# A change to a kernel

A Trainium2 kernel in raw Bass. Each change is traced through the code before it is run; then its result is given, and at the end why.

## The inputs

From the reference program:

~~~python
kernel_name = 'mk_xattn_ffn_d2_seqx_r4_fc6c06'
~~~

The reference program's inputs, by name, type and shape:

~~~text
x: float32 [128, 128, 256]
ctx_1024: float32 [128, 128, 256]
mask_1x1xSxS2_ik1: int32 [1, 1, 128, 128]
L0_xattn_w_q: float32 [256, 256]
L0_xattn_b_q: float32 [256]
L0_xattn_w_k: float32 [256, 256]
L0_xattn_b_k: float32 [256]
L0_xattn_w_v: float32 [256, 256]
L0_xattn_b_v: float32 [256]
L0_xattn_w_o: float32 [256, 256]
L0_xattn_b_o: float32 [256]
L0_ffn_Wg: float32 [256, 8]
L0_ffn_bg: float32 [8]
L0_ffn_W1: float32 [8, 256, 1024]
L0_ffn_b1: float32 [8, 1024]
L0_ffn_W2: float32 [8, 1024, 256]
L0_ffn_b2: float32 [8, 256]
L1_xattn_Wv: float32 [16, 16]
L1_xattn_Wk: float32 [16, 16]
L1_xattn_Wq: float32 [16, 16]
L1_xattn_Wo: float32 [256, 256]
L1_xattn_bo: float32 [256]
L1_ffn_W_fc: float32 [1024, 256]
L1_ffn_W_proj: float32 [256, 1024]
~~~

## The kernel

This version passes the check below. Parts that the changes do not touch are left out, as marked.

~~~python
from contextlib import ExitStack
import numpy as np
import concourse.bass as bass
from concourse import mybir
F32 = mybir.dt.float32
F16 = mybir.dt.float16
BF16 = mybir.dt.bfloat16
I32 = mybir.dt.int32
U32 = mybir.dt.uint32
ALU = mybir.AluOpType
ACT = mybir.ActivationFunctionType
AX = mybir.AxisListType
P = 128
S = 128
D = 256
KB = D // P
HEADS = 16
DK = D // HEADS
PAIR = 2
QB = HEADS // 2
EXP = 8
HID = 1024
HB = HID // P
EPS = 1e-5
LN_X, CTX_X, W_X, QK_X, Y_X, H_X = 10, 6, 8, 6, 6, 6
# ... lines 26 to 28 left out
PARTS = 3
CHUNKS = 4
CH = 4
# ... lines 32 to 34 left out
KEPT = 3e38
LOOP = 4
NOT_TURNED = 3
CUT_BY_MIN, CUT_BY_PRODUCT = (1,), (3,)
def p2(e):
    return float(2.0 ** e)
class Unit:
    def __init__(self, base, off):
        self.base, self.off = base, off
        self.slot, self.slot4 = off % 2, off % 4
        self.static = isinstance(base, int)
        self.no = base * LOOP + off
        self.turn = base * (LOOP // 2) + off // 2
# ... lines 48 to 52 left out
    def __init__(self, sem, per=1):
        self.sem, self.per = sem, per
    def wait(self, eng, unit, k=None):
        k = self.per if k is None else k
        v = unit.no * self.per + k
        if unit.static and v <= 0:
            return
        eng.wait_ge(self.sem, v)
class DmaSig:
    def __init__(self, sems, n=1):
        self.sems, self.n = sems, n
    def inc(self, dma, unit):
        dma.then_inc(self.sems[unit.slot], 16)
    def wait(self, eng, unit):
        if unit.static and unit.no < 0:
            return
        eng.wait_ge(self.sems[unit.slot], (unit.turn + 1) * (16 * self.n))
def settle(eng, ticks):
    eng.sem_inc(ticks, 1)
def run_steps(eng, tasks, count, depth, then=None, then_depth=0, start=0):
# ... lines 73 to 84 left out
    def __init__(self, users, count):
        self.users, self.count = users, count
        self.at = {u[0]: i for i, u in enumerate(users)}
# ... lines 88 to 97 left out
class Kit:
    def __init__(self, nc, ctx, stage, whole=None):
        self.nc, self.ctx, self.stage, self.whole, self.sems = nc, ctx, stage, whole or self, []
    def sb(self, name, shape, dt):
        return self.ctx.enter_context(self.nc.sbuf_tensor(f"{self.stage}_{name}", shape, dt))
    def ps(self, name, banks=1):
        return self.ctx.enter_context(self.nc.psum_tensor(f"{self.stage}_{name}", [P, 512 * banks], F32))
    def sem(self, name):
        self.whole.sems.append(self.nc.alloc_semaphore(name=f"{self.stage}_{name}"))
        return self.whole.sems[-1]
# ... lines 108 to 127 left out
    c = {"ident": k.sb("ident", [P, P], F32), "identb": k.sb("identb", [P, P], BF16),
         "ident16": k.sb("ident16", [P, P], F16)}
# ... lines 130 to 151 left out
        out[name] = tuple(k.sb(f"{name}_{x}", [P, n_in // P, n_out], F16) for x in ("hi", "lo"))
# ... lines 153 to 155 left out
def prepare_weights(kk, c, out, mats, rows, lifted=None):
    loads, turned, plain, biases, parts_of, raws = [], [], [], [], {}, {}
    bank = [kk.ps(f"prep_ps{i}") for i in range(2)]
    for name, w, tr in mats:
        r, n = w.shape
        hi, lo = out[name]
# ... lines 162 to 180 left out
    s_ld, s_t, s_hi, s_lo, s_row, s_clear, s_lift = (
        kk.sem(f"prep_{x}") for x in ("ld", "t", "hi", "lo", "row", "clear", "lift"))
    if lifted:
        column, kept, given, total = (kk.sb(f"lift_{x}", [P, KB], F32) for x in ("bq", "bk", "u", "sum"))
        s_col = kk.sem("prep_col")
    def jobs():
        for n, (blocks, hi, lo, x, _) in enumerate(turned):
            yield bank[n % 2][:, 0:len(blocks) * P], hi, lo, x, n + 1
        for src, hi, lo, x in plain + biases:
            yield src, hi, lo, x, 0
    count = len(turned) + len(plain) + len(biases)
    def sync(sp):
        for to, src in loads:
            sp.dma_start(to, src).then_inc(s_ld, 16)
        if lifted:
            for to, b in zip((column, kept), lifted[1:]):
                sp.dma_start(to[:, :].unsqueeze(2), b.rearrange("o (b p) -> p b o", p=P),
                             allow_slow_non_contiguous=True).then_inc(s_col, 16)
# ... lines 199 to 230 left out
        for n, (blocks, hi, lo, _, name) in enumerate(turned):
# ... lines 232 to 238 left out
    def scalar(act):
        act.wait_ge(s_ld, 16 * len(loads))
        for src, hi, lo, x, t in jobs():
            if t:
                act.wait_ge(s_t, t)
            act.activation(hi, src, ACT.Copy, scale=p2(x)).then_inc(s_hi, 1)
    def vector(v):
        if lifted:
            lift(v)
        v.wait_ge(s_ld, 16 * len(loads))
        for n, (src, hi, lo, x, t) in enumerate(jobs()):
            v.wait_ge(s_hi, n + 1)
            v.scalar_tensor_tensor(out=lo, in0=src, scalar=p2(x), in1=hi, op0=ALU.mult,
                                   op1=ALU.subtract).then_inc(s_lo, 1)
    return {"sync": sync, "tensor": tensor, "scalar": scalar, "vector": vector}, clear_rows, place_rows, (s_lo, count)
def output_bias(kk, w, io, ready):
    column, given = kk.sb("bv_column", [P, KB, 1], F32), kk.sb("bo_rows", [P, D], F32)
    wide = kk.sb("bv_wide", [P, KB, P], F32)
    hi, lo = kk.sb("bv_hi", [P, KB, P], F16), kk.sb("bv_lo", [P, KB, P], F16)
    bank = kk.ps("bv_ps")
    s_ld, s_v, s_pe = (kk.sem(f"bv_{x}") for x in ("ld", "v", "pe"))
    def sync(sp):
        sp.dma_start(column[:, :, :], io["L0_xattn_b_v"].rearrange("o (b p) -> p b o", p=P),
                     allow_slow_non_contiguous=True).then_inc(s_ld, 16)
        sp.dma_start(given[:, :], io["L0_xattn_b_o"].to_broadcast([P, D])).then_inc(s_ld, 16)
    def tensor(pe):
        s_lo, count = ready
        pe.wait_ge(s_lo, count)
        pe.wait_ge(s_v, 3)
        for kb in range(KB):
            m = three_passes(pe, bank[:, 0:D], hi[:, kb, :], lo[:, kb, :], w["wo"][0][:, kb, :], w["wo"][1][:, kb, :],
                             kb == 0, kb == KB - 1)
        m.then_inc(s_pe, 1)
# ... lines 272 to 280 left out
        v.scalar_tensor_tensor(out=w["bo_b"][:, :], in0=bank[:, 0:D], scalar=p2(-Y_X - W_X), in1=given[:, :],
                               op0=ALU.mult, op1=ALU.add)
    return {"sync": sync}, {"tensor": tensor, "vector": vector}
class Norm:
    def __init__(self, k, name, c, ticks_v, ticks_g, valid, products=2, xn=None):
        self.c, self.ticks_v, self.ticks_g, self.valid = c, ticks_v, ticks_g, valid
# ... lines 287 to 294 left out
        made = xn or [k.sb(f"{name}_xn{i}", [P, PAIR, D], F32) for i in range(products)]
# ... lines 296 to 366 left out
def v4(t):
    return t.rearrange("p (b n) -> p b n", b=KB)
def attention(nc, k0, c, w, io, n_seq, first, split_ahead=None, halves=None, then=None, lent=None):
    units = n_seq // PAIR
    NP = 4
    DEPTH = 12
# ... lines 373 to 376 left out
    with ExitStack() as ctx:
# ... lines 378 to 403 left out
        md = [nc.dram_tensor(f"max_scratch{int(first)}{i}", (PARTS * HEADS, PAIR * S), F16, kind="Internal").ap()
# ... lines 405 to 421 left out
        s_q, s_k, s_v, s_qh, s_ql, s_kh, s_kl, s_ve = (g(n) for n in "s_q s_k s_v s_qh s_ql s_kh s_kl s_vev".split())
# ... lines 423 to 435 left out
        read = {"y0": (s_yn, 1), "y1": (s_yn, 2), "t_y": (s_yl, 1), "o": (s_x1, 1), "t_max": (s_mte, 1),
                "t_x": (s_xl, 1), "q": (s_ql, 1), "k": (s_kl, 1), "v": (s_ve, 1),
                "t_c": (s_cl, 1)}
# ... lines 439 to 449 left out
        def follow(engine, eng):
            return not first and dict(then=more[engine](eng), then_depth=NEXT_DEPTH, start=NEXT_START[engine]) or {}
        def leaving(name, eng):
            task = more[name](eng)
            return DEPTH, lambda u: task(u.no - units + DEPTH)
# ... lines 455 to 459 left out
            def go(u):
                if with_min:
                    s_e.wait(eng, u, n + 1)
                else:
                    s_x[n].wait(eng, u)
                keep, op = (w["keep_min"], ALU.min) if with_min else (w["keep"], ALU.mult)
                p_n = pt[n][:, :, :]
                eng.tensor_tensor(p_n, p_n, keep[:, :].unsqueeze(1).to_broadcast([P, HB2, S]), op).then_inc(s_cut[n].sem, 1)
# ... lines 468 to 473 left out
        with nc.Block() as block:
            @block.sync
            def _(sp):
# ... lines 477 to 532 left out
                def stack_k(u):
                    if u.static and u.no < len(kS):
                        sp.wait_ge(s_fill, len(m3) + 2 * (u.no + 1))
                    if not first:
                        s_st.wait(sp, u.back(4))
                        for hh in range(2):
                            to = kS[u.slot4][64 * hh:64 * hh + 3 * DK, :, :]
# ... lines 540 to 550 left out
                def place_max(u):
                    d_m.wait(sp, u)
                    for hh in range(2):
                        src = md[u.slot].rearrange("(i h b) n -> h i b n", i=PARTS, h=2)[hh]
                        at = 64 * hh + 3 * DK
                        d_mp.inc(sp.dma_start(qS[u.slot4][at:at + PARTS, :, :], src), u)
                if first:
                    tasks = [(5, place_max), (3, stack_k), (2, store_q), (9, store_x1), (0, load_x), (4, store_ct),
                             (4, store_max), (9, store_h), (0, load_c), (2, store_k), (2, stack_q)]
                else:
                    tasks = [(6, load_c), (5, store_max), (3, stack_q), (10, store_x1), (8, load_r), (5, place_max),
                             (2, store_q), (12, store_h), (0, load_xT), (2, stack_k)]
                run_steps(sp, tasks + ([(0, ahead), (5, keep_ahead), leaving("sync", sp)] if first else []), units, DEPTH, **follow("sync", sp))
                if more:
                    more["sync_end"](sp)
                for s in range(2):
                    end = Unit(0, units - 2 + s)
                    d_x1.wait(sp, end)
                    d_h.wait(sp, end)
                    if first:
                        d_ct.wait(sp, end)
            @block.gpsimd
            def _(p):
# ... lines 574 to 584 left out
                def maxima(u):
# ... lines 586 to 603 left out
                def ctx_as_v(u):
# ... lines 605 to 607 left out
                    p.tensor_copy(vx[u.slot4][:, :, :, 0:DK],
                                  cin[u.slot][:, :, :].rearrange("p a (h d) -> p a h d", d=DK)).then_inc(s_ve.sem, 1)
                def norm0(u):
# ... lines 611 to 616 left out
                def bias_x(u):
# ... lines 618 to 620 left out
                    p.tensor_tensor(x, x, w["bo_b"][:, :].unsqueeze(1).to_broadcast([P, PAIR, D]),
                                    ALU.add).then_inc(s_xb.sem, 1)
                def rstd1(u):
                    ln1.rstd(p, u)
                    ln1.shift(p, u)
                def rows1(u):
                    d_h.wait(p, u.back(2))
                    ln1.split_rows(p, u, hr[u.slot], s_hrh, s_hr)
                def low_ahead(u):
                    for n in split_ahead.due(u):
                        split_ahead.low(p, n)
                if first:
                    tasks = [(6, bias_x), (8, maxima), (5, norm0), (12, rstd1), (12, rows1), (7, low_ahead)]
                else:
                    tasks = [(10, rstd1), (6, cut(p, 3)), (11, rows1), (5, ctx_as_v), (3, maxima)]
                run_steps(p, tasks, units, DEPTH, **follow("gpsimd", p))
            @block.tensor
            def _(pe):
                ident = c["ident"][:, :]
                def free(name, u):
                    bank_of[name].wait(pe, name, u)
                def t_x(u):
                    ln0.s_xn.wait(pe, u)
                    free("t_x", u)
                    transpose_pair(pe, ring["t_x"], ln0.xn[u.slot], ident).then_inc(s_tx.sem, 1)
                def t_c(u):
                    d_c.wait(pe, u)
                    free("t_c", u)
                    transpose_pair(pe, ring["t_c"], cin[u.slot], ident).then_inc(s_tc.sem, 1)
# ... lines 650 to 711 left out
                    def go(u):
                        s_mx.wait(pe, u, n)
                        mask_tiles(score_bank, w["mask"], w["mask_x"])
# ... lines 715 to 738 left out
                    def go(u):
                        s_e.wait(pe, u, n)
                        mask_tiles(score_t_bank, w["maskT"], w["maskT_x"])
# ... lines 742 to 764 left out
                    def go(u):
                        s_ye.wait(pe, u, a + 1)
                        free(f"y{a}", u)
                        for ch in range(CHUNKS):
                            at = slice(ch * P, (ch + 1) * P)
                            m = pe.transpose(ring[f"y{a}"][:, at], yE[u.slot][:, a, at], ident)
                        m.then_inc(s_yt.sem, 1)
# ... lines 772 to 798 left out
                    def go(u):
                        after.wait(act, u)
                        for f, ago in freed:
                            f.wait(act, u.back(ago))
                        act.activation(slot_of(dst, u)[:, 0, :, :], v4(src), ACT.Copy, scale=scale,
                                       bias=bias).then_inc(done.sem, 1)
# ... lines 805 to 843 left out
                    def go(u):
                        s_e.wait(act, u, n + 1)
                        act.activation(pt[n][:, :, :], pt[n][:, :, :], ACT.Exp, scale=-1.0).then_inc(s_x[n].sem, 1)
                    return go
                def copy_y(a):
                    def go(u):
                        s_av.wait(act, u, 2 * (a + 1))
                        s_yt.wait(act, u.back(2), a + 1)
                        act.activation(yE[u.slot][:, a, :], av_bank[:, :], ACT.Copy).then_inc(s_ye.sem, 1)
# ... lines 853 to 876 left out
                    def go(u):
                        after.wait(v, u)
                        for f, ago in freed:
                            f.wait(v, u.back(ago))
                        v.scalar_tensor_tensor(out=slot_of(dst, u)[:, w0 + 1, :, :], in0=v4(src), scalar=scale,
                                               in1=slot_of(dst, u)[:, w0, :, :], op0=ALU.mult,
                                               op1=ALU.subtract).then_inc(done.sem, 1)
# ... lines 884 to 921 left out
                    def go(u):
                        s_s.wait(v, u, n + 1)
                        if n == 0:
                            s_m3.wait(v, u.back(2))
                        to = mx[u.slot][:, a, :].rearrange("p (h g j) -> p h g j", h=2, g=2)[:, :, g4, :]
                        v.tensor_reduce(to, score_bank[:, :].rearrange("p (h j n) -> p h j n", h=2, j=CH), AX.X,
                                        ALU.max).then_inc(s_mx.sem, 1)
# ... lines 929 to 949 left out
def gate_products(pe, bank, w, c, hT, sequences=PAIR):
    hi, lo = w["wg"]
    for a in range(sequences):
        out = bank[:, a * EXP:(a + 1) * EXP]
        at = slice(a * S, (a + 1) * S)
# ... lines 955 to 965 left out
    for name, to in (("L1_ffn_W_fc", "wfr"), ("L1_ffn_W_proj", "wpr")):
        rows, cols = io[name].shape
# ... lines 968 to 972 left out
LENT_BLOCKS = [("w1", 2), ("w1", 3), ("w1", 0), ("w1", 1), ("w1", 5), ("w1", 6), ("w1", 4), ("w2", 0), ("w2", 4), ("w2", 8),
# ... lines 974 to 980 left out
        rows = slice(j % 2 * HB // 2, (j % 2 + 1) * HB // 2)
# ... lines 982 to 984 left out
    def __init__(self, io, region, halves, sems):
        self.sources, self.halves = expert_sources(io), halves
        self.raw = [region[:, i * HID:(i + 1) * HID] for i in range(AHEAD)]
        self.staged = [region[:, (AHEAD + i) * HID:(AHEAD + i + 1) * HID].bitcast(F16) for i in range(AHEAD)]
        self.split = io["split"]
        self.s_ld, self.s_hi, self.s_scaled, self.s_lo, self.s_kept = sems
# ... lines 991 to 1000 left out
        both = t.rearrange("p (b t n) -> p b t n", b=HB // 2, t=2)
# ... lines 1002 to 1005 left out
    def load(self, sp, n):
        if n >= AHEAD:
            sp.wait_ge(self.s_lo, n - AHEAD + 1)
        sp.dma_start(self.view(n), self.sources[n]).then_inc(self.s_ld[n % AHEAD], 16)
    def high(self, act, n):
        act.wait_ge(self.s_ld[n % AHEAD], 16 * (n // AHEAD + 1))
        if n >= SPLIT_AHEAD + AHEAD:
            act.wait_ge(self.s_kept[n % AHEAD], 16 * ((n - SPLIT_AHEAD) // AHEAD))
        hi = self.parts(n)[0]
        act.activation(hi, self.raw_as(n, hi), ACT.Copy, scale=p2(W_X)).then_inc(self.s_hi, 1)
# ... lines 1016 to 1018 left out
        act.activation(raw, raw, ACT.Copy, scale=p2(W_X)).then_inc(self.s_scaled, 1)
    def low(self, g, n):
        g.wait_ge(self.s_scaled, n + 1)
        hi, lo = self.parts(n)
        g.tensor_tensor(lo, self.raw_as(n, hi), hi, ALU.subtract).then_inc(self.s_lo, 1)
# ... lines 1024 to 1031 left out
    arena = k.sb("experts", [P, 2 * EXP * HID + EXP * HB * 2 * D], F16)
# ... lines 1033 to 1038 left out
            "b1": k.sb("b1T", [P, EXP * HB], F32), "idx": k.sb("idx", [1, n_seq // PAIR + 1, 8], U32)}
# ... lines 1040 to 1056 left out
def passage(k, bank, before, c, w, late, io, idx_d, split_ahead, n_seq):
    units = n_seq // PAIR
# ... lines 1059 to 1110 left out
    def tensor(pe):
        def go(step):
            if step == 4:
                before["scores"].wait(pe, last)
                pe.wait_ge(s_h, 16)
                gate_products(pe, bank[0], late, c, h0, 1).then_inc(s_gp, 1)
                pe.wait_ge(s_b, 16)
                pe.transpose(bank[1][:, 0:EXP * HB], b1r, c["ident"][0:EXP * HB, 0:EXP * HB]).then_inc(s_t, 1)
        return go
    def vector(v):
        def go(step):
            if step == 4:
                v.wait_ge(s_gp, 1)
                v.tensor_scalar(logits, bank[0][:, 0:EXP], p2(-LN_X - W_X), None, ALU.mult).then_inc(s_gv, 1)
# ... lines 1125 to 1129 left out
                v.tensor_copy(w["b1"][:, :], bank[1][:, 0:EXP * HB])
# ... lines 1131 to 1137 left out
    return {"sync": sync, "tensor": tensor, "vector": vector, "sync_end": sync_end}
def read_experts(nc, eng, idx, row, cols):
    at = idx[0:1, bass.ds(row, 1), cols].rearrange("p o n -> p (o n)")
# ... lines 1141 to 1147 stand in the diff
        k = Kit(nc, ctx, f"{k0.stage}_loop", k0.whole)
        two = lambda name, shape, dt: [k.sb(f"{name}{i}", shape, dt) for i in range(2)]
        hT = two("moe_h", [P, 2, KB, PAIR * S], F16)
# ... lines 1151 to 1163 left out
        NB = 3
        hid_bank = [k.ps(f"hid{i}") for i in range(NB)]
        def hid(u, n):
# ... lines 1167 to 1172 stand in the diff
        s_g, s_gl, s_g8, s_gates = k.sig("m_g"), k.sig("m_gl"), k.sig("m_g8", PAIR), k.sig("m_gates", 5)
        d_h, d_x, d_o, d_xr = k.dsig("m_h"), k.dsig("m_x"), k.dsig("m_o"), k.dsig("m_xr")
        xt = two("moe_xt", [P, 2, KB, PAIR * S], F16)
        d_tr, d_ts = k.dsig("m_tr"), k.dsig("m_ts")
        turned = units - NOT_TURNED
        d_ks = k.dsig("m_ks", 6)
        ln = Norm(k, "ln0b", c, k.sem("ticks_v"), k.sem("ticks_g"), late["valid"], products=1)
# ... lines 1180 to 1183 left out
        w["b2"] = k.sb("b2", [P, EXP * D], F32)[:, :]
# ... lines 1185 to 1191 left out
        with nc.Block() as block:
            @block.sync
            def _(sp):
                def load(u):
                    s_m1.wait(sp, u.back(2))
                    d_h.inc(columns_in(sp, hT[u.slot][:, :, :, :], io["h"][u.no]), u)
                    if u.no == 0:
                        sp.dma_start(w["b2"], io["L0_ffn_b2"].rearrange("(o e) d -> o (e d)", o=1).to_broadcast([P, EXP * D])
                                     ).then_inc(s_b2, 16)
                    s_x2.wait(sp, u.back(2))
                    d_x.inc(sp.dma_start(x1[u.slot][:, :, :], x1v[u.no]), u)
# ... lines 1203 to 1212 left out
                def load_turned(u):
                    n, at = divmod(u.no - units // 2, 3)
                    if n in range(4) and not at:
# ... lines 1216 to 1218 left out
                        to, src = (late["wf"], io["wfr"]) if n < 2 else (late["wp"], io["wpr"])
                        sp.dma_start(to[n % 2], src[n % 2], transpose=True).then_inc(s_late, 16)
                def store_rows(u):
                    s_xr.wait(sp, u)
                    d_xr.inc(rows_out(sp, io["xn"][u.no], xr[u.slot][:, :, :, :]), u)
                def store(u):
                    s_xb.wait(sp, u)
                    d_o.inc(sp.dma_start(x2v[u.no], x2[u.slot][:, :, :]), u)
                def stack_k(u):
                    hi, lo = io["ct"][u.no][0], io["ct"][u.no][1]
                    for hh in range(2):
                        for i, part in enumerate((hi, lo, hi)):
                            src = part.rearrange("(b h d) n -> h d b n", h=2, d=DK)[hh]
                            d_ks.inc(sp.dma_start(io["ks"][u.no][hh, i * DK:(i + 1) * DK], src), u)
                def turn(u):
                    if u.no < turned:
                        d_xr.wait(sp, u)
                        d_ts.wait(sp, u.back(2))
                        d_tr.inc(columns_in(sp, xt[u.slot][:, :, :, :], io["xn"][u.no]), u)
                def store_turned(u):
                    if u.no < turned:
# ... lines 1240 to 1247 stand in the diff
                    d_ls.wait(sp, Unit(0, len(pieces) - 2 + s))
                    d_ks.wait(sp, Unit(0, units - 2 + s))
                    d_ts.wait(sp, Unit(0, turned - 2 + s))
            @block.gpsimd
            def _(g):
                def gates(u):
# ... lines 1254 to 1257 left out
                    g.tensor_tensor(gd[s][:, :], g8[s][:, :, 1], g8[s][:, :, 0], ALU.subtract).then_inc(s_gates.sem, 1)
# ... lines 1259 to 1261 left out
                    g.tensor_scalar(gs[s][:, :], ge[s][:, :], 1.0, p2(H_X + W_X), ALU.add, ALU.mult).then_inc(s_gates.sem, 1)
# ... lines 1263 to 1265 left out
                    g.tensor_tensor(gate[s][:, :, 1], gate[s][:, :, 0], ge[s][:, :], ALU.mult).then_inc(s_gates.sem, 1)
                def factors(u):
                    ln.rstd(g, u)
                    ln.shift(g, u)
                def rows(u):
                    d_xr.wait(g, u.back(2))
                    ln.split_rows(g, u, xr[u.slot], s_xrh, s_xr)
                def bias(u):
                    x = x2[u.slot][:, :, :]
                    g.tensor_tensor(x, x, late["bo_b"][:, :].unsqueeze(1).to_broadcast([P, PAIR, D]),
                                    ALU.add).then_inc(s_xb.sem, 1)
                def halves(u):
# ... lines 1278 to 1281 left out
                    g.tensor_scalar(lw[:, :], lw[:, :], p2(W_X), None, ALU.mult).then_inc(s_lx.sem, 1)
                    s_lx.wait(g, u)
# ... lines 1284 to 1290 stand in the diff
                def read(u):
                    values = read_experts(nc, pe, w["idx"], u.no, slice(0, 6))
# ... lines 1293 to 1316 left out
                def down(n, table):
                    a, ex, half = n // 4, n // 2 % 2, n % 2
                    def go(u):
# ... lines 1320 to 1324 left out
                        for j in range(4):
                            row = w["w2"][:, bass.ds(e, 1), 4 * half + j, :, :].rearrange("p o t n -> p (o t n)")
                            pe.matmul(o[:, :], hh[n % NH][:, j, :], row, start=half == 0 and j == 0, stop=False,
                                      skip_group_check=True)
                            m = pe.matmul(o[:, 0:D], hl[n % NH][:, j, :], row[:, 0:D], start=False,
                                          stop=half == 1 and j == 3, skip_group_check=True)
                        m.then_inc(s_m2.sem, 1)
                    return go
                def gate_logits(u):
                    d_h.wait(pe, u)
                    s_gl.wait(pe, u.back(1))
                    gate_products(pe, gate_bank, late, c, hT[u.slot]).then_inc(s_g.sem, 1)
                tasks = [(1, read), (2, read_last), (1, gate_logits)]
# ... lines 1338 to 1343 stand in the diff
                e_now = {}
                def read(u):
                    e_now.update(enumerate(read_experts(nc, act, w["idx"], u.no, slice(2, 6))))
                def gelu(n):
                    a, ex, half = n // 4, n // 2 % 2, n % 2
                    def go(u):
# ... lines 1350 to 1352 left out
                        for j in range(4):
                            i = act.activation(hf[n % NF][:, j, :], hid(u, n)[:, j * S:(j + 1) * S], ACT.Gelu,
                                               bias=w["b1"][:, bass.ds(e * HB + (4 * half + j), 1)],
                                               scale=p2(-LN_X - W_X))
                        i.then_inc(s_ge.sem, 1)
                    return go
                def norm(u):
# ... lines 1360 to 1366 stand in the diff
                    def go(u):
                        s_ge.wait(v, u, n + 1)
                        s_m2.wait(v, u, n + 1 - NH)
                        v.tensor_scalar(hh[n % NH][:, :, :], hf[n % NF][:, :, :], p2(H_X), None, ALU.mult)\
# ... lines 1371 to 1377 left out
                def read(u):
                    if u.no == 0:
                        v.wait_ge(s_b2, 16)
                        v.tensor_scalar(w["b2"], w["b2"], p2(H_X + W_X), None, ALU.mult).then_inc(s_b2x, 1)
# ... lines 1382 to 1385 left out
                def top(u):
# ... lines 1387 to 1389 left out
                    v.tensor_scalar(gl[u.slot][:, :, :], gate_bank[:, 0:PAIR * EXP].rearrange("p (a n) -> p a n", a=PAIR),
                                    p2(-LN_X - W_X), None, ALU.mult).then_inc(s_gl.sem, 1)
# ... lines 1392 to 1403 left out
                            v.scalar_tensor_tensor(out=at, in0=w["b2"][:, bass.ds(e_now[2 * a + ex] * D, D)],
                                                   scalar=weight(u, a, ex), in1=at, op0=ALU.mult,
                                                   op1=ALU.add).then_inc(s_t.sem, 1)
                    return go
                def add(a):
                    def go(u):
# ... lines 1410 to 1413 left out
                        for i in range(4):
                            ex, part = i // 2, i % 2
                            to, done = (at, s_t) if i < 3 else (x2[u.slot][:, a, :], s_x2)
                            s_t.wait(v, u, 5 * a + i + 2)
                            v.scalar_tensor_tensor(out=to, in0=y_bank[a][ex][:, part * D:(part + 1) * D],
                                                   scalar=weight(u, a, ex), in1=at,
                                                   op0=ALU.mult, op1=ALU.add).then_inc(done.sem, 1)
# ... lines 1421 to 1425 left out
                for n in range(NC):
# ... lines 1427 to 1429 left out
                    if n == 5:
                        tasks.append((1, add_bias(0)))
                    if n == 3:
                        tasks.append((2, norm_stats))
# ... lines 1434 to 1440 stand in the diff
            "wo": (k.sb("wo2_hi", [P, KB, D], F16), k.sb("wo2_lo", [P, KB, D], F16)),
# ... lines 1442 to 1521 stand in the diff
    y, one = np.float32(y), np.float32(FIRE)
    mem, n = np.float32(0), 0
# ... lines 1524 to 1531 left out
        lo, hi = 0, int(np.array(4.0 * FIRE, np.float32).view(np.uint32))
# ... lines 1533 to 1540 left out
def spiking(k, w, io, n_seq, hid_bank, y_bank, spare, before):
    units = n_seq // PAIR
    NC = HB // 2
# ... lines 1544 to 1573 left out
        def load(u):
            s_m1.wait(sp, u.back(2))
            if u.no >= units - 2:
                before["h"].wait(sp, u)
            d_h.inc(columns_in(sp, hT[u.slot][:, :, :, :], io["h3"][u.no]), u)
# ... lines 1579 to 1628 left out
        tasks = []
# ... lines 1630 to 1635 left out
            def go(u):
                s_m1.wait(act, u, n + 1)
                if u.no == 0:
                    before["products"].wait(act, ended)
                s_q.wait(act, u.back(1), n + 1)
                act.activation(r[n][:, :, :], v4(hid_bank[n]), ACT.Relu,
                               scale=p2(F_X // 2 - LN_X - W_X)).then_inc(s_r.sem, 1)
            return go
        def square(n):
            def go(u):
                s_r.wait(act, u, n + 1)
                s_m2.wait(act, u.back(1), n + 1)
                act.activation(fh[n][:, :, :], r[n][:, :, :], ACT.Square).then_inc(s_hi.sem, 1)
# ... lines 1649 to 1654 left out
        tasks = []
# ... lines 1656 to 1662 left out
            def go(u):
                s_r.wait(g, u, n + 1)
                if u.no == 0:
                    before["products"].wait(g, ended)
                wait_low(g, u.back(1), n)
                g.tensor_tensor(q[n][:, :, :], r[n][:, :, :], r[n][:, :, :], ALU.mult).then_inc(s_q.sem, 1)
            return go
        def low(n):
            return lambda u: low_part(g, u, n)
        tasks = []
# ... lines 1673 to 1695 left out
        def low(n):
            return lambda u: low_part(v, u, n)
        return [(1, low(0)), (1, low(1))] + [(2, count(n)) for n in range(STEPS)] + [(2, add_spikes)]
    return {"sync": sync, "sync_end": sync_end, "tensor": tensor, "scalar": scalar, "gpsimd": gpsimd, "vector": vector}
def build(nc, io, n_seq=128):
    with ExitStack() as ctx:
# ... lines 1702 to 1708 left out
        io["wfr"] = nc.dram_tensor("wfr_scratch", (2, HID, D), F16, kind="Internal").ap()
        io["wpr"] = nc.dram_tensor("wpr_scratch", (2, D, HID), F16, kind="Internal").ap()
# ... lines 1711 to 1713 left out
        region = k.sb("region", [P, 4 * HID], F32)
        halves = [k.sb(f"w1_first_{x}", [P, EXP, HID], F16) for x in ("hi", "lo")]
        io["split"] = nc.dram_tensor("split_scratch", (len(LENT_BLOCKS), P, 2 * HID), F16, kind="Internal").ap()
        w_late = late_views(region)
# ... lines 1718 to 1721 left out
        with ExitStack() as c12:
            w_experts = expert_buffers(Kit(nc, c12, "lent"), n_seq, halves)
            with ExitStack() as c1:
# ... lines 1725 to 1731 left out
                w["bo_b"] = k1.sb("bo_b", [P, D], F32)
                with ExitStack() as tmp:
                    kk = Kit(nc, tmp, "prep1", k1)
                    split, clear_rows, place_rows, ready = prepare_weights(
# ... lines 1736 to 1742 stand in the diff
                attention(nc, k1, c, w, io, n_seq, True, split_ahead=split_ahead, lent=lent_to_attention(w_experts),
                          then=lambda k, banks, others, pt, before: passage(k, banks[0:2], before, c, w_experts, w_late, io,
                                                                            idx_d, split_ahead, n_seq))
                k1.end_phase()
# ... lines 1747 to 1753 stand in the diff
            attention(nc, k3, c, w_late, io, n_seq, False, halves=halves, then=lambda k, *shared: spiking(k, w_late, io, n_seq, *shared))
_ROWS = ("L0_xattn_b_q", "L0_xattn_b_k", "L0_xattn_b_v", "L0_xattn_b_o", "L0_ffn_bg", "L1_xattn_bo")
def kernel(**inputs):
# ... lines 1757 to 1760 left out
    arrays, io = {}, {}
# ... lines 1762 to 1768 left out
        io[key] = nc.dram_tensor(f"in_{key}", a.shape, mybir.dt.from_np(a.dtype), kind="ExternalInput").ap()
    n_seq = io["x"].shape[0]
# ... lines 1771 to 1774 left out
~~~

## The check

Each version is built for the chip and then run in the instruction-level simulator with its race detector on. The run must end, and the outputs must be finite and agree with the reference within bounds. A version can fail by a data race, a semaphore race, a deadlock, NaN or inf, wrong values, a read of memory that it has not written, or a refusal by the build. The simulator fills memory that was never written with NaN and refuses most reads of bytes that still belong to an earlier tile.

## Change 1, to the kernel above

~~~diff
--- before.py
+++ after.py
@@ -1141,7 +1141,7 @@
     _, values = nc.values_load_multi_w_load_instructions(at, engines=[eng.engine], min_val=0, max_val=EXP - 1,
                                                          skip_runtime_bounds_check_because="VectorE has clamped them")
     return values
-def experts(nc, k0, c, w, late, io, n_seq, spare):
+def experts(nc, k0, c, w, late, io, n_seq, spare, region):
     units = n_seq // PAIR
     NC = PAIR * 2 * 2
     with ExitStack() as ctx:
@@ -1167,6 +1167,7 @@
             return hid_bank[(u.no * NC + n) % NB]
         y_bank = [[k.ps(f"moe_y{a}{ex}") for ex in range(2)] for a in range(PAIR)]
         gate_bank = k.ps("moe_gate")
+        shared_heads = SharedHeads(k, c, late, io, region, gate_bank)
         gl, g8 = two("moe_gl", [P, PAIR, EXP], F32), two("moe_g8", [P, PAIR, EXP], F32)
         gate = two("moe_gate", [P, PAIR, 2], F32)
         gd, ge, gs = (two(f"moe_{x}", [P, PAIR], F32) for x in ("gd", "ge", "gs"))
@@ -1240,8 +1241,9 @@
                         d_tr.wait(sp, u)
                         d_ts.inc(sp.dma_start(io["xnt"][u.no], xt[u.slot][:, :, :, :]), u)
                 run_steps(sp, [(5, store_turned), (4, turn), (3, store_late), (2, load_late), (0, load), (1, stack_k),
-                               (3, store_rows), (3, store), (1, load_turned)], units, 3)
+                               (3, store_rows), (3, store), (1, load_turned), (1, shared_heads.sync(sp))], units, 3)
                 sp.wait_ge(s_late, 64)
+                sp.wait_ge(shared_heads.s_cross, 64)
                 for s in range(2):
                     d_o.wait(sp, Unit(0, units - 2 + s))
                     d_xr.wait(sp, Unit(0, units - 2 + s))
@@ -1284,7 +1286,7 @@
                     g.tensor_copy(lh[:, :], lw[:, :]).then_inc(s_lh.sem, 1)
                     s_lh.wait(g, u)
                     g.tensor_tensor(ll[:, :], lw[:, :], lh[:, :], ALU.subtract).then_inc(s_ll.sem, 1)
-                run_steps(g, [(1, gates), (2, factors), (2, rows), (2, bias), (2, halves)], units, 3)
+                run_steps(g, [(1, gates), (2, factors), (2, rows), (2, bias), (2, halves), (1, shared_heads.gpsimd(g))], units, 3)
             @block.tensor
             def _(pe):
                 e_now, e_before = {}, {}
@@ -1338,6 +1340,7 @@
                 for n in range(NC):
                     tasks.append((1, up(n)))
                     tasks.append((1, down(n - 3, e_now)) if n >= 3 else (2, down(n + NC - 3, e_before)))
+                tasks.append((1, shared_heads.tensor(pe)))
                 run_steps(pe, tasks, units, 3)
             @block.scalar
             def _(act):
@@ -1360,7 +1363,7 @@
                     s_xr.wait(act, u.back(1))
                     ln.apply_act(act, u, x2[u.slot])
                 run_steps(act, [(1, read)] + [(1, gelu(n)) for n in range(6)] + [(2, norm)]
-                          + [(1, gelu(n)) for n in range(6, NC)], units, 3)
+                          + [(1, gelu(n)) for n in range(6, NC)] + [(1, shared_heads.scalar(act))], units, 3)
             @block.vector
             def _(v):
                 def split(n):
@@ -1434,7 +1437,7 @@
                     if n == 2:
                         tasks.append((2, add(1)))
                     if n == NC - 1:
-                        tasks += [(1, add(0)), (1, add_bias(1))]
+                        tasks += [(1, add(0)), (1, add_bias(1)), (1, shared_heads.vector(v))]
                 run_steps(v, tasks, units, 3)
 def shared_head_buffers(k):
     return {"wa": (k.sb("wa_hi", [P, 1, P], F16), k.sb("wa_lo", [P, 1, P], F16)),
@@ -1442,80 +1445,139 @@
             "mask": k.sb("mask4", [P, CH * S], BF16), "maskT": k.sb("maskT4", [P, CH * S], BF16),
             "keep": k.sb("keep", [P, S], F32), "keep_min": k.sb("keep_min", [P, S], F32), "mask_x": k.sb("mask4x", [P, CH * S], BF16), "maskT_x": k.sb("maskT4x", [P, CH * S], BF16), "valid": k.sb("valid", [P, PAIR], F32),
             "bo_b": k.sb("bo_b", [P, D], F32)}
-def prepare_shared_heads(kk, c, w, io):
-    masked = -1e20 * p2(2 * QK_X)
-    bd = [kk.sb(f"bd{i}", [P, P], F32) for i in range(3)]
-    wo = kk.sb("wo_raw2", [P, KB, D], F32)
-    woT = kk.sb("woT2", [P, KB, D], F32)
-    mi = kk.sb("mask_int", [P, S], I32)
-    kept, away = kk.sb("mask_kept", [P, S], F32), kk.sb("mask_away", [P, PAIR], F32)
-    b1, b2, b3, b4 = (kk.ps(f"sh_ps{i}") for i in range(4))
-    s_z, s_ld, s_mk, s_pe, s_v, s_a, s_row, s_turned, s_cross = (
-        kk.sem(f"sh_{x}") for x in ("z", "ld", "mk", "pe", "v", "a", "row", "turned", "cross"))
-    def gpsimd(g):
-        for t in bd:
-            g.memset(t[:, :], 0.0).then_inc(s_z, 1)
-        g.dma_start(mi[:, :], io["mask"].rearrange("a b s n -> (a b s) n")).then_inc(s_mk, 16)
-        g.dma_start(w["bo_b"][:, :], io["L1_xattn_bo"].to_broadcast([P, D])).then_inc(s_ld, 16)
-        g.dma_start(wo[:, :, :], io["L1_xattn_Wo"].rearrange("(b p) n -> p b n", p=P)).then_inc(s_ld, 16)
-        g.wait_ge(s_z, 3)
-        for t, name in zip(bd, ("Wq", "Wk", "Wv")):
-            for h in range(P // DK):
-                at = slice(h * DK, (h + 1) * DK)
-                g.dma_start(t[at, at], io[f"L1_xattn_{name}"]).then_inc(s_ld, 16)
-        def cross(to, given):
-            g.dma_start(to[0:64, :], given[64:128, :]).then_inc(s_cross, 16)
-            g.dma_start(to[64:128, :], given[0:64, :]).then_inc(s_cross, 16)
-        g.wait_ge(s_v, 1 + CH)
-        cross(w["mask_x"], w["mask"])
-        g.wait_ge(s_turned, CH)
-        cross(w["maskT_x"], w["maskT"])
-        g.wait_ge(s_cross, 64)
-    def tensor(pe):
-        pe.wait_ge(s_ld, 16 * (3 * (P // DK) + 2))
-        pe.matmul(b1[:, 0:P], bd[0][:, :], bd[1][:, :], start=True, stop=True).then_inc(s_pe, 1)
-        for ib in range(KB):
-            for ob in range(KB):
-                m = pe.transpose(b2[:, ib * D + ob * P:ib * D + (ob + 1) * P], wo[:, ob, ib * P:(ib + 1) * P],
-                                 c["ident"][:, :])
-        m.then_inc(s_pe, 1)
-        pe.wait_ge(s_v, 1)
-        for ib in range(KB):
-            m = pe.matmul(b3[:, ib * D:(ib + 1) * D], bd[2][:, :], woT[:, ib, :], start=True, stop=True)
-        m.then_inc(s_pe, 1)
-        pe.wait_ge(s_v, 1 + CH)
-        pe.transpose(b4[:, 0:S // 2].bitcast(BF16), w["mask"][:, 0:S], c["identb"][:, :]).then_inc(s_pe, 1)
-    def scalar(act):
-        act.wait_ge(s_pe, 1)
-        act.activation(w["wa"][0][:, 0, :], b1[:, 0:P], ACT.Copy, scale=p2(W_X)).then_inc(s_a, 1)
-        act.wait_ge(s_pe, 3)
-        act.activation(w["wo"][0][:, :, :], v4(b3[:, :]), ACT.Copy, scale=p2(W_X)).then_inc(s_a, 1)
+def prepare_valid(kk, w, io):
+    mi, kept = kk.sb("mask_int", [P, S], I32), kk.sb("mask_kept", [P, S], F32)
+    s_mask, s_kept = kk.sem("valid_mask"), kk.sem("valid_kept")
+    def sync(sp):
+        sp.dma_start(mi[:, :], io["mask"].rearrange("a b s n -> (a b s) n")).then_inc(s_mask, 16)
+        sp.dma_start(w["bo_b"][:, :], io["L1_xattn_bo"].to_broadcast([P, D])).then_inc(s_mask, 16)
     def vector(v):
-        v.wait_ge(s_pe, 2)
-        v.tensor_copy(woT[:, :, :], v4(b2[:, :])).then_inc(s_v, 1)
-        v.wait_ge(s_mk, 16)
-        v.tensor_scalar(kept[:, :], mi[:, :], 0.0, None, ALU.not_equal).then_inc(s_row, 1)
-        v.wait_ge(s_row, 1)
+        v.wait_ge(s_mask, 32)
+        v.tensor_scalar(kept[:, :], mi[:, :], 0.0, None, ALU.not_equal).then_inc(s_kept, 1)
+        v.wait_ge(s_kept, 1)
         for a in range(PAIR):
-            v.tensor_reduce(w["valid"][:, a:a + 1], kept[:, :], AX.X, ALU.max).then_inc(s_row, 1)
-        v.wait_ge(s_row, 1 + PAIR)
-        v.tensor_scalar(away[:, :], w["valid"][:, :], masked, None, ALU.mult).then_inc(s_row, 1)
-        v.wait_ge(s_row, 2 + PAIR)
+            v.tensor_reduce(w["valid"][:, a:a + 1], kept[:, :], AX.X, ALU.max)
+    return {"sync": sync, "vector": vector}
+class SharedHeads:
+    def __init__(self, k, c, w, io, region, bank):
+        self.c, self.w, self.io = c, w, io
+        self.bd = [region[:, i * P:(i + 1) * P] for i in range(3)]
+        self.wo = region[:, 3 * P:3 * P + KB * D].rearrange("p (b n) -> p b n", b=KB)
+        self.woT = region[:, 3 * P + KB * D:3 * P + 2 * KB * D].rearrange("p (b n) -> p b n", b=KB)
+        end = 3 * P + 2 * KB * D
+        self.mi, self.away = region[:, end:end + P].bitcast(I32), region[:, end + P:end + P + PAIR]
+        self.narrow, self.wide = bank[:, P:2 * P], bank[:, 2 * P:2 * P + D]
+        self.turned_mask = bank[:, P:P + S // 2].bitcast(BF16)
+        self.s_zero, self.s_ld, self.s_mask, self.s_product, self.s_turned, self.s_high = (
+            k.sem(f"sh_{x}") for x in "zero ld mask product turned high".split())
+        self.s_woT, self.s_masked, self.s_maskT, self.s_cross, self.s_low = (
+            k.sem(f"sh_{x}") for x in "woT masked maskT cross low".split())
+    def zero(self, g):
+        for t in self.bd:
+            g.memset(t, 0.0).then_inc(self.s_zero, 1)
+    def load(self, sp):
+        sp.dma_start(self.mi, self.io["mask"].rearrange("a b s n -> (a b s) n")).then_inc(self.s_mask, 16)
+        sp.dma_start(self.wo, self.io["L1_xattn_Wo"].rearrange("(b p) n -> p b n", p=P)).then_inc(self.s_ld, 16)
+    def load_heads(self, sp, i):
+        sp.wait_ge(self.s_zero, 3)
+        for h in range(P // DK):
+            at = slice(h * DK, (h + 1) * DK)
+            sp.dma_start(self.bd[i][at, at], self.io[f"L1_xattn_W{'qkv'[i]}"]).then_inc(self.s_ld, 16)
+    def multiply(self, pe):
+        pe.wait_ge(self.s_ld, 16 * (3 * (P // DK) + 1))
+        pe.matmul(self.narrow, self.bd[0], self.bd[1], start=True, stop=True).then_inc(self.s_product, 1)
+    def turn(self, pe, ib):
+        pe.wait_ge(self.s_ld, 16 * (3 * (P // DK) + 1))
+        if ib:
+            pe.wait_ge(self.s_woT, ib)
+        for ob in range(KB):
+            m = pe.transpose(self.wide[:, ob * P:(ob + 1) * P], self.wo[:, ob, ib * P:(ib + 1) * P], self.c["ident"][:, :])
+        m.then_inc(self.s_turned, 1)
+    def fold(self, pe, ib):
+        pe.wait_ge(self.s_woT, KB)
+        if ib:
+            pe.wait_ge(self.s_low, 1 + ib)
+        pe.matmul(self.wide, self.bd[2], self.woT[:, ib, :], start=True, stop=True).then_inc(self.s_product, 1)
+    def turn_mask(self, pe):
+        pe.wait_ge(self.s_masked, CH)
+        pe.wait_ge(self.s_low, 2 + KB)
+        pe.transpose(self.turned_mask, self.w["mask"][:, 0:S], self.c["identb"][:, :]).then_inc(self.s_turned, 1)
+    def high(self, act, n):
+        act.wait_ge(self.s_product, n + 1)
+        to, src = (self.w["wa"][0][:, 0, :], self.narrow) if n == 0 else (self.w["wo"][0][:, n - 1, :], self.wide)
+        act.activation(to, src, ACT.Copy, scale=p2(W_X)).then_inc(self.s_high, 1)
+    def low(self, v, n):
+        v.wait_ge(self.s_high, n + 1)
+        hi, lo, src = ((self.w["wa"][0][:, 0, :], self.w["wa"][1][:, 0, :], self.narrow) if n == 0 else
+                       (self.w["wo"][0][:, n - 1, :], self.w["wo"][1][:, n - 1, :], self.wide))
+        v.scalar_tensor_tensor(out=lo, in0=src, scalar=p2(W_X), in1=hi, op0=ALU.mult, op1=ALU.subtract).then_inc(self.s_low, 1)
+    def keep_turned(self, v, ib):
+        v.wait_ge(self.s_turned, ib + 1)
+        v.tensor_copy(self.woT[:, ib, :], self.wide).then_inc(self.s_woT, 1)
+    def masks(self, v):
+        masked = -1e20 * p2(2 * QK_X)
+        v.wait_ge(self.s_mask, 16)
+        v.tensor_scalar(self.away, self.w["valid"][:, :], masked, None, ALU.mult).then_inc(self.s_low, 1)
+        v.wait_ge(self.s_low, 1)
         for j in range(CH):
-            v.tensor_scalar(w["mask"][:, j * S:(j + 1) * S], mi[:, :], 0.0, away[:, 0:1], ALU.is_equal,
-                            ALU.mult).then_inc(s_v, 1)
-        v.wait_ge(s_a, 1)
-        v.scalar_tensor_tensor(out=w["wa"][1][:, 0, :], in0=b1[:, 0:P], scalar=p2(W_X), in1=w["wa"][0][:, 0, :],
-                               op0=ALU.mult, op1=ALU.subtract)
-        v.wait_ge(s_a, 2)
-        v.scalar_tensor_tensor(out=w["wo"][1][:, :, :], in0=v4(b3[:, :]), scalar=p2(W_X),
-                               in1=w["wo"][0][:, :, :], op0=ALU.mult, op1=ALU.subtract)
-        v.wait_ge(s_pe, 4)
+            v.tensor_scalar(self.w["mask"][:, j * S:(j + 1) * S], self.mi, 0.0, self.away[:, 0:1], ALU.is_equal,
+                            ALU.mult).then_inc(self.s_masked, 1)
+    def turned_masks(self, v):
+        v.wait_ge(self.s_turned, KB + 1)
         for j in range(CH):
-            v.tensor_copy(w["maskT"][:, j * S:(j + 1) * S], b4[:, 0:S // 2].bitcast(BF16)).then_inc(s_turned, 1)
-        v.tensor_scalar(w["keep"][:, :], b4[:, 0:S // 2].bitcast(BF16), 0.0, None, ALU.is_equal)
-        v.tensor_scalar(w["keep_min"][:, :], b4[:, 0:S // 2].bitcast(BF16), 0.0, KEPT, ALU.is_equal, ALU.mult)
-    return {"tensor": tensor, "scalar": scalar, "vector": vector, "gpsimd": gpsimd}
+            v.tensor_copy(self.w["maskT"][:, j * S:(j + 1) * S], self.turned_mask).then_inc(self.s_maskT, 1)
+        v.tensor_scalar(self.w["keep"][:, :], self.turned_mask, 0.0, None, ALU.is_equal)
+        v.tensor_scalar(self.w["keep_min"][:, :], self.turned_mask, 0.0, KEPT, ALU.is_equal, ALU.mult)
+    def cross(self, sp, to, given, made):
+        sp.wait_ge(made, CH)
+        for i in range(2):
+            sp.dma_start(to[64 * i:64 * i + 64, :], given[64 * (1 - i):64 * (1 - i) + 64, :]).then_inc(self.s_cross, 16)
+    def sync(self, sp):
+        def go(u):
+            if u.no == 2:
+                self.load(sp)
+            elif u.no in (3, 4, 5):
+                self.load_heads(sp, u.no - 3)
+            elif u.no == 14:
+                self.cross(sp, self.w["mask_x"], self.w["mask"], self.s_masked)
+            elif u.no == 25:
+                self.cross(sp, self.w["maskT_x"], self.w["maskT"], self.s_maskT)
+        return go
+    def tensor(self, pe):
+        def go(u):
+            if u.no == 8:
+                self.multiply(pe)
+                self.turn(pe, 0)
+            elif u.no == 11:
+                self.turn(pe, 1)
+            elif u.no in (14, 17):
+                self.fold(pe, (u.no - 14) // 3)
+            elif u.no == 20:
+                self.turn_mask(pe)
+        return go
+    def scalar(self, act):
+        def go(u):
+            if u.no in (9, 15, 18):
+                self.high(act, (9, 15, 18).index(u.no))
+        return go
+    def vector(self, v):
+        def go(u):
+            if u.no == 7:
+                self.masks(v)
+            elif u.no == 9:
+                self.keep_turned(v, 0)
+            elif u.no in (10, 16, 19):
+                self.low(v, (10, 16, 19).index(u.no))
+            elif u.no == 12:
+                self.keep_turned(v, 1)
+            elif u.no == 22:
+                self.turned_masks(v)
+        return go
+    def gpsimd(self, g):
+        def go(u):
+            if u.no == 1:
+                self.zero(g)
+        return go
 F_X = 4
 STEPS, BETA, FIRE = 5, 0.9, 1.0
 def spikes_of(y):
@@ -1736,7 +1798,7 @@
                         kk, c, w, mats, gate_bias, ("wq", io["L0_xattn_b_q"], io["L0_xattn_b_k"]))
                     load_bias, fold_bias = output_bias(kk, w, io, ready)
                     together(nc, {"gpsimd": clear_rows}, make_constants, load_bias, split, fold_bias, {"sync": place_rows},
-                             prepare_shared_heads(kk, c, w_late, io))
+                             prepare_valid(kk, w_late, io))
                 split_ahead = SplitAhead(io, region, halves, (
                     [k1.sem(f"raw_there{i}") for i in range(AHEAD)], k1.sem("raw_high"), k1.sem("raw_scaled"),
                     k1.sem("raw_low"), [k1.sem(f"raw_kept{i}") for i in range(AHEAD)]))
@@ -1747,7 +1809,7 @@
             with ExitStack() as c2:
                 k2 = Kit(nc, c2, "phase2")
                 spare = k2.sb("spare", [P, 5 * HID], F32)
-                experts(nc, k2, c, w_experts, w_late, io, n_seq, spare)
+                experts(nc, k2, c, w_experts, w_late, io, n_seq, spare, region)
                 k2.end_phase()
         with ExitStack() as c3:
             k3 = Kit(nc, c3, "phase3")
~~~

### Trace

1. The hunks, in order.
 - `experts` gains `region`. `SharedHeads` is built on `gate_bank`: `narrow` is columns 128-255, `wide` 256-511, `turned_mask` 128-159.
 - SP, GpSimd, TensorE, ScalarE and VectorE each get a last task at lag 1, and SP's tail waits for `s_cross` 64.
 - `prepare_shared_heads` becomes `prepare_valid` (mask, `valid`, `bo_b`) plus the class. There are eleven semaphores: zero, ld, mask, product, turned, high, woT, masked, maskT, cross, low.
 - In `region`, `bd` is columns 0-383, `wo` 384-895, `woT` 896-1407, `mi` 1408-1535, `away` 1536-1537.

2. Space and names. `region` has `4 * HID` = 4096 columns and the last one used is 1537. `wide` ends at 2·128+256 = 512, the end of one bank. The class takes no new SBUF or PSUM tensor. `valid` and `bo_b` are still written, by `prepare_valid`. `wa`, `wo`, both masks, their `_x` copies, `keep` and `keep_min` are all still written by the class, before the third stage uses them.

3. Is `u.no == 8` usable? `divmod(u.no - units // 2, 3)` with `n in range(4)` in the same SP step list already needs an integer. With n_seq 128, `units` is 64 and units 1 to 25 all occur.

4. Do the late weights overwrite `region` too soon? `load_turned` first issues at u = 32. SP passed u = 25 only after `made` = `s_maskT` reached 4. That follows `s_turned` 3, which follows `s_low` 4, which follows both folds; `s_masked` 4 stands in front of the mask transpose as well. So `bd`, `wo`, `woT`, `mi` and `away` are finished with by then. The body of `late_views` is left out.

5. DMA waits. Head loads wait for `s_zero` 3, one per memset. `s_ld` receives 1 + 3·8 = 25 completions, and TensorE waits for 16·25, the full count. `s_mask` has one DMA and a wait of 16. `s_cross` gets four DMAs and a wait of 64. The Trainium skill (DMA: Bandwidth & Descriptors) says an intermediate value does not tell which bytes have landed. Each of these waits asks for everything issued, so none is met by a mixture.

6. Values of `s_low`: `away` makes 1, `low(0)` 2, `low(1)` 3, `low(2)` 4. `fold(1)` waits for `1 + ib` = 2, yet it overwrites `wide`, which `low(1)` reads. Is that a race? The wait itself covers only `low(0)`. `low(1)` is last in VectorE step 17 (u = 16). `fold(1)` is last in TensorE step 18 (u = 17), after `down(0)` to `down(4)` of unit 17. Those read `hh`, which `split` of unit 17 writes on VectorE after `low(1)`. `down`'s wait lines are left out, but the data it consumes requires that order. The count is short and the pipeline covers it.

7. Other reuse of `wide`: `turn(1)` waits for `s_woT` 1, `fold(0)` for 2, and `turn_mask` for `s_low` 4. Their values match `keep_turned(0)`, `keep_turned(1)` and `low(2)`.

8. Waits across units for a cycle. ScalarE u = 9 needs TensorE u = 8; VectorE u = 10 needs ScalarE u = 9; TensorE u = 11 needs VectorE u = 9; VectorE u = 12 needs TensorE u = 11; fold u = 14 needs u = 12; VectorE u = 22 needs TensorE u = 20. SP at u = 14 and 25 waits for VectorE u = 7 and 22, and `(0, load)` has already run one unit ahead. Every edge points back, so nothing waits for ever.

9. Operands. GpSimd touches only SBUF. VectorE takes one PSUM input per instruction. `narrow` and `wide` are fp32, and the BF16 transpose writes a dense 128-element run starting on a word. SP's DMAs have no printed cast.

10. Now the shared bank. TensorE also writes `gate_bank` every unit: `gate_products(pe, gate_bank, late, c, hT[u.slot])`, guarded only by `d_h` and `s_gl.wait(pe, u.back(1))`. Columns are disjoint (0-15 against 128 and up), but the bank and all quadrants are the same. The Trainium skill (PSUM) says two engines on one bank and quadrant at once collide even at different addresses, with wrong reads, and that the guard belongs on bank × quadrant.

11. Is ScalarE's `high(0)` ordered against the gate matmuls? It is last in ScalarE step 10, after `gelu(7)` of unit 9. It therefore follows `up(7)` of unit 9 and also the transposes of `turn(0)`, since matmuls complete in order. The next gate write, `gate_logits(10)`, stands early in TensorE step 11, after `up(7)` and `down(4)` of unit 9. Its waits need the `hT` load and the previous `s_gl`. `down(4)` needs `gelu(4)` and `split(4)`. No printed line makes it wait for `high(0)`, and nothing makes `high(0)` wait for it.

12. The same on VectorE. `turned_masks` is last in step 23 (u = 22): six reads of the bank. `gate_logits(23)` in TensorE step 24 waits for `s_gl` of unit 22, raised by `top(22)`; the lag of `top` is left out, but at lag 1 or less it stands no later than the appended tail. By then TensorE has passed `down(4)` of unit 22, which needs `split(4)`. VectorE still has `split(5)`, `add_bias(0)`, `split(6)`, `split(7)`, `add(0)`, `add_bias(1)` and then these reads. The pair is unordered. `low(0)`, `low(1)`, `low(2)` and both `keep_turned` calls meet the next unit's gate matmul the same way.

13. Do the written bits hurt? A gate group's start clears bits, not data, over the bank. TensorE issues each group whole within one task, and the products here are single matmuls, so no partial sum is lost. Values are sound if the accesses do not collide.

14. Weighing. Buffers, counts and cross-stage order hold; the short `s_low` count is covered. What stays open is one bank used by TensorE for gate logits while ScalarE and VectorE read the shared-head products, ordered by step placement only. A bank-level race check should report it, first around units 9 and 10. A check by bytes, or by actual overlap, could let it through. The forecast is a data race in the form of a PSUM bank conflict, with real doubt about how strictly disjoint columns are judged.

Verdict before the run: it fails with a data race (chance of passing: 47 in 100).

### Result

The version failed with a data race.

~~~text
PsumBankConflict: PSUM bank conflict (core 0): Activation READ(phase2_loop_moe_gate) and the earlier PE WRITE(phase2_loop_moe_gate) both use PSUM bank 7, partitions 0-31, and nothing orders them: the earlier instruction is PE instruction #13347 and engine Activation is only synchronized with PE instructions through #13325.
Prior Instruction I-41427 :  PE Matmult out=[dt.float32@phase2_loop_moe_gate_set+8:[[512, 128], [1, 8]]] in=[dt.float16@all_bg_rows_set:[[8, 128], [1, 8]], dt.float16@all_ones10_set:[[256, 128], [1, 128]]] start_tensor_calc=False stop_tensor_calc=True tile_size=(128, 128) tile_position=(0, 0)  update:S[phase2_loop_m_g]++1
Current Instruction I-105929 : ACT Activation wait:S[phase2_loop_sh_product]>=1 out=[dt.float16@all_wa_hi_set:[[128, 128], [1, 128]]] in=[dt.float32@phase2_loop_moe_gate_set+128:[[512, 128], [1, 128]], 0, 256, 0] func=ActivationFunctionType.Copy  update:S[phase2_loop_sh_high]++1
~~~

## Trying a fix

Steps 10 to 12 found this: I-105929 is `high(0)`, I-41427 a gate matmul on `moe_gate`, bank 7. PE #13347 lies beyond #13325, the last that Activation is ordered after. Every handover needs waits, including `top(u)` before the products and `keep_turned(0)` before `high(0)`.

~~~diff
--- before.py
+++ after.py
@@ -1336,4 +1336,5 @@
                     d_h.wait(pe, u)
                     s_gl.wait(pe, u.back(1))
+                    shared_heads.bank_read(pe, u)
                     gate_products(pe, gate_bank, late, c, hT[u.slot]).then_inc(s_g.sem, 1)
                 tasks = [(1, read), (2, read_last), (1, gate_logits)]
@@ -1341,5 +1342,5 @@
                     tasks.append((1, up(n)))
                     tasks.append((1, down(n - 3, e_now)) if n >= 3 else (2, down(n + NC - 3, e_before)))
-                tasks.append((1, shared_heads.tensor(pe)))
+                tasks.append((1, shared_heads.tensor(pe, s_gl)))
                 run_steps(pe, tasks, units, 3)
             @block.scalar
@@ -1364,5 +1365,5 @@
                     ln.apply_act(act, u, x2[u.slot])
                 run_steps(act, [(1, read)] + [(1, gelu(n)) for n in range(6)] + [(2, norm)]
-                          + [(1, gelu(n)) for n in range(6, NC)] + [(1, shared_heads.scalar(act))], units, 3)
+                          + [(1, gelu(n)) for n in range(6, NC)] + [(1, shared_heads.scalar(act, s_gl))], units, 3)
             @block.vector
             def _(v):
@@ -1432,5 +1433,5 @@
                         tasks.append((1, top))
                     if n == 5:
-                        tasks.append((1, add_bias(0)))
+                        tasks += [(1, add_bias(0)), (1, shared_heads.vector(v))]
                     if n == 3:
                         tasks.append((2, norm_stats))
@@ -1438,5 +1439,5 @@
                         tasks.append((2, add(1)))
                     if n == NC - 1:
-                        tasks += [(1, add(0)), (1, add_bias(1)), (1, shared_heads.vector(v))]
+                        tasks += [(1, add(0)), (1, add_bias(1))]
                 run_steps(v, tasks, units, 3)
 def shared_head_buffers(k):
@@ -1494,8 +1495,13 @@
             m = pe.transpose(self.wide[:, ob * P:(ob + 1) * P], self.wo[:, ob, ib * P:(ib + 1) * P], self.c["ident"][:, :])
         m.then_inc(self.s_turned, 1)
+    def bank_read(self, pe, u):
+        for no, sem, count in ((10, self.s_woT, 1), (10, self.s_high, 1), (11, self.s_low, 2), (13, self.s_woT, KB),
+                               (16, self.s_high, 2), (17, self.s_low, 3), (19, self.s_high, 3), (20, self.s_low, 4),
+                               (23, self.s_maskT, CH)):
+            if u.no == no:
+                pe.wait_ge(sem, count)
     def fold(self, pe, ib):
         pe.wait_ge(self.s_woT, KB)
-        if ib:
-            pe.wait_ge(self.s_low, 1 + ib)
+        pe.wait_ge(self.s_low, 2 + ib)
         pe.matmul(self.wide, self.bd[2], self.woT[:, ib, :], start=True, stop=True).then_inc(self.s_product, 1)
     def turn_mask(self, pe):
@@ -1505,4 +1511,6 @@
     def high(self, act, n):
         act.wait_ge(self.s_product, n + 1)
+        if n == 0:
+            act.wait_ge(self.s_woT, 1)
         to, src = (self.w["wa"][0][:, 0, :], self.narrow) if n == 0 else (self.w["wo"][0][:, n - 1, :], self.wide)
         act.activation(to, src, ACT.Copy, scale=p2(W_X)).then_inc(self.s_high, 1)
@@ -1525,8 +1533,8 @@
     def turned_masks(self, v):
         v.wait_ge(self.s_turned, KB + 1)
+        v.tensor_scalar(self.w["keep"][:, :], self.turned_mask, 0.0, None, ALU.is_equal)
+        v.tensor_scalar(self.w["keep_min"][:, :], self.turned_mask, 0.0, KEPT, ALU.is_equal, ALU.mult)
         for j in range(CH):
             v.tensor_copy(self.w["maskT"][:, j * S:(j + 1) * S], self.turned_mask).then_inc(self.s_maskT, 1)
-        v.tensor_scalar(self.w["keep"][:, :], self.turned_mask, 0.0, None, ALU.is_equal)
-        v.tensor_scalar(self.w["keep_min"][:, :], self.turned_mask, 0.0, KEPT, ALU.is_equal, ALU.mult)
     def cross(self, sp, to, given, made):
         sp.wait_ge(made, CH)
@@ -1544,6 +1552,8 @@
                 self.cross(sp, self.w["maskT_x"], self.w["maskT"], self.s_maskT)
         return go
-    def tensor(self, pe):
+    def tensor(self, pe, s_gl):
         def go(u):
+            if u.no in (8, 11, 14, 17, 20):
+                s_gl.wait(pe, u)
             if u.no == 8:
                 self.multiply(pe)
@@ -1556,7 +1566,8 @@
                 self.turn_mask(pe)
         return go
-    def scalar(self, act):
+    def scalar(self, act, s_gl):
         def go(u):
             if u.no in (9, 15, 18):
+                s_gl.wait(act, u)
                 self.high(act, (9, 15, 18).index(u.no))
         return go
~~~

`s_gl` puts each product or ScalarE read after `top(u)`; `bank_read` puts the next gate matmul after every reader, and `s_maskT` now follows both keep reads. VectorE's task moves before `split(6)`, so TensorE need not wait for `split(6)`, `split(7)`, `add(0)` and `add_bias(1)` before the next gate matmul. The main risk is deadlock: the ring sizes and `top`'s exact place are left out, though `add_bias(0)` likely needs `top`'s gates first. A hidden conflict elsewhere is less likely. Chance of passing: 82 in 100.

The patched version passed the check.

The run confirms the repair in the simulator; it was not run on a chip. The patch cures the fault by real waits in both directions and between the readers. `gate_logits` now waits for shared-head reads in eight units. Some waits are redundant, such as `s_woT` 1 beside `s_high` 1 in unit 10, and no hunk was tested alone. The absence of deadlock rested partly on left-out lines, as the forecast said.

## Why change 1 failed

The Trainium skill (PSUM) gives the rule, and the check applies it: engines that share a PSUM bank and quadrant need ordering, even at disjoint columns. Before the change the products were made in the preparation ahead of the first attention, in PSUM tensors of their own, `sh_ps0` to `sh_ps3`, and not among the loop's gate matmuls.

On a chip, by the same page, harm comes if the accesses overlap: `PSUM_COLLISION` and wrong reads.

The trace in hindsight. The forecast was right. Step 11 decided it, naming `high(0)` and the unordered `gate_logits(10)`; the message agrees, though it gives no unit. Step 1 gives `turned_mask` as columns 128-159, which is false: `S // 2` is 64, so it is 128-191. Step 7 lists `turn_mask` under reuse of `wide`, but it writes columns of `narrow`. Neither slip changes the verdict. Step 11's claim about `down(4)` rests on left-out lines. Step 12 had to assume the lag of `top`; a context line of the patch, `tasks.append((1, top))`, shows it as 1. The result settles step 14's doubt: columns 8-15 against 128-255 are judged by bank and partitions. The VectorE reads of step 12 are a second instance of the fault; the patched version orders them through `bank_read`. The trace tested neither the product writes against `top(u)` of the same unit nor `high(0)` against `keep_turned(0)`, both at u = 9 in that bank; the patched version orders both pairs.

To carry over. When new work is placed in the spare columns of a PSUM bank that a loop already uses, check that a chain of waits orders each old access against each new one wherever the two are on different engines, whichever comes first, and judge by bank and quadrant instead of by column. Check the new accesses of different engines against each other as well.
